# A change to a kernel

A Trainium2 kernel in raw Bass. Each change is traced through the code before it is run; then its result is given, and at the end why.

## The inputs

From the reference program:

~~~python
kernel_name = 'mk_audio_tower_d1_tok_audfeat1024_r4_d98b23'
~~~

The reference program's inputs, by name, type and shape:

~~~text
x: float32 [32, 750, 256]
L0_attn_Wq: float32 [256, 256]
L0_attn_Wk: float32 [256, 256]
L0_attn_Wv: float32 [256, 256]
L0_attn_Wb: float32 [256, 4]
L0_attn_conv_q_w: float32 [256, 4]
L0_attn_conv_k_w: float32 [256, 4]
L0_attn_conv_v_w: float32 [256, 4]
L0_attn_fir_short_w: float32 [4, 64, 3]
L0_attn_fir_long_w: float32 [4, 64, 63]
L0_attn_mlp_w1: float32 [288, 512]
L0_attn_mlp_b1: float32 [512]
L0_attn_mlp_w2: float32 [512, 16]
L0_attn_mlp_b2: float32 [16]
L0_attn_gate_log_temp: float32 [4]
L0_attn_o_norm_w: float32 [64]
L0_attn_Wo: float32 [256, 256]
L0_ffn_proj_w: float32 [6, 256]
L0_ffn_anchors: float32 [6, 6]
L0_ffn_routing_temp: float32 []
L0_ffn_w1: float32 [6, 256, 128]
L0_ffn_w2: float32 [6, 128, 256]
~~~

## The kernel

This version passes the check below. Parts that the changes do not touch are left out, as marked.

~~~python
from contextlib import ExitStack
import concourse.bass as bass
from concourse import mybir
F32 = mybir.dt.float32
ALU = mybir.AluOpType
ACT = mybir.ActivationFunctionType
AX = mybir.AxisListType
P = 128
D = 256
HALF = D // P
SEG, STEP = 256, 2
BLK = 3
T = BLK * P
# ... lines 14 to 20 left out
NE, DE, ND = 6, 128, 6
SC = 32
# ... lines 23 to 29 left out
QT, KBT, KT, KTOK, VTOK = (n * HALF * T for n in range(5))
# ... lines 31 to 36 left out
    def __init__(self, sem, per, primed=1):
        self.sem, self.per, self.primed = sem, per, primed
    def now(self, it, k=None):
        return self.sem, (it + self.primed) * self.per + (self.per if k is None else k)
    def before(self, it, back=1):
# ... lines 42 to 57 left out
    NB = x.shape[0]
# ... lines 59 to 76 left out
        bank = banks()
# ... lines 78 to 111 left out
def first_phase(nc, x, w, shared, v_all, early):
    NB, dram, bank, ident, upper, expanded = (shared[k] for k in ("NB", "dram", "bank", "ident", "upper", "expanded"))
    with ExitStack() as c:
# ... lines 115 to 243 left out
        with nc.Block() as block:
            @block.sync
            def _(sp):
# ... lines 247 to 285 left out
                def load_early(c):
# ... lines 287 to 289 left out
                    elif c <= NE:
# ... lines 291 to 481 left out
            def _(act):
# ... lines 483 to 487 left out
                def exp_scores(n, b):
                    act.wait_ge(*negmax_ready.now(n))
                    act.activation(E[:, b, :], bank[2][:, b * P:(b + 1) * P], ACT.Exp, bias=negmax[:, b:b + 1],
                                   scale=float(D) ** -0.5, accum_out=rs[:, b:b + 1]).then_inc(probs_ready.sem, 1)
# ... lines 492 to 494 left out
                def divide_attn(n, b):
# ... lines 496 to 499 left out
                    act.activation(H[:, b, :], attn_bank[b // 2][:, (b % 2) * D:(b % 2 + 1) * D], ACT.Copy,
                                   scale=rinv[:, b:b + 1]).then_inc(h_ready.sem, 1)
# ... lines 502 to 507 left out
                def exp_beta(n):
                    act.wait_ge(*hvk_ready.now(n))
                    act.wait_ge(*beta_step.before(n))
                    act.activation(eb[:, :].rearrange("p (b h) -> p b h", b=BLK), hvk[:, :, 2 * NH:],
                                   ACT.Exp, scale=-1.0).then_inc(eb_ready.sem, 1)
# ... lines 513 to 525 left out
                def last_tap(n, j):
# ... lines 527 to 529 left out
                    act.activation(Y[:, j, :], proj_bank[j][:, 0:T], ACT.Copy, scale=convw[:, j, CK - 1:CK])\
# ... lines 531 to 794 left out
def early_weights(nc, ctx):
    def sb(name, shape):
        return ctx.enter_context(nc.sbuf_tensor(name, shape, F32))
    return dict(w1g=sb("w1g", [P, HALF, MLP]), w1e=sb("w1e", [P, HALF, NE, DE]),
# ... lines 799 to 808 left out
def third_phase_weights(nc, ctx, early):
# ... lines 810 to 819 left out
    router = sb("router", [P, HALF, SC])
    anchors = sb("anchors", [BLK * SC, BLK, NE])
    rclip = sb("rclip", [P, 1])
    w2e = sb("w2e", [P, NE, D])
    itemp = sb("itemp", [P, NH])
    return dict(first_done=early["first_done"], w1g=w1g, w1s=w1s, b1g=b1g, w2g=w2g, b2g=b2g, fold=fold, wo=wo, onw=onw, router=router, anchors=anchors,
                rclip=rclip, w1e=w1e, w2e=w2e, itemp=itemp)
def load_third_phase_weight(nc, sp, w, tail, n, setup):
# ... lines 828 to 842 left out
    if n == 4:
        sp.wait_ge(setup, ZEROED)
        with nc.allow_non_contiguous_dma(reason="a few columns, once"):
            load(tail["b2g"][0:GO, :], w["mlp_b2"].unsqueeze(1))
            for b in range(BLK):
                load(tail["anchors"][b * SC:b * SC + ND, b, :], w["ffn_anchors"].rearrange("e d -> d e"))
# ... lines 849 to 851 left out
    if n in (6, 7):
        with nc.allow_non_contiguous_dma(reason="a few columns, once"):
            load(tail["router"][:, n - 6, 0:NE], w["ffn_proj_w"][:, (n - 6) * P:(n - 5) * P].rearrange("e p -> p e"))
# ... lines 855 to 859 left out
FIRST_DONE = 16 * (1 + NE + 2)
FACTORS_CLEARED = 3 + 2
NT = 4
CONSTANTS = ZEROED + 2 + NE - 1 + 1
def second_phase(nc, w, shared, v_all, stage, tail, solve, load_packs, load_factors, spent):
    NB, dram, bank, ident, upper, expanded = (shared[k] for k in ("NB", "dram", "bank", "ident", "upper", "expanded"))
    CG = 8
    with ExitStack() as c:
# ... lines 868 to 878 left out
        with nc.Block() as block:
# ... lines 880 to 927 left out
            def _(act):
# ... lines 929 to 940 left out
                def clear(dst, rows, width):
                    act.activation(dst, upper[rows, 0:1].broadcast_to([rows.stop - rows.start, width]), ACT.Copy, scale=0.0)\
                        .then_inc(setup_act, 1)
                def between(g, j):
                    if g == 1 and j == 0:
# ... lines 946 to 948 left out
                        act.activation(tail["r12"][:, 0:NH], tail["s12"][:, 0:NH], ACT.Exp, scale=-1.0).then_inc(setup_act, 1)
# ... lines 950 to 999 left out
            def _(dve):
# ... lines 1001 to 1004 left out
                dve.memset(tail["router"][:, :, NE:], 0.0).then_inc(setup, 1)
                dve.memset(tail["b2g"][:, :], 0.0).then_inc(setup, 1)
                dve.memset(tail["anchors"][:, :, :], 0.0).then_inc(setup, 1)
# ... lines 1008 to 1010 left out
                for e in range(1, NE):
# ... lines 1012 to 1040 left out
def third_phase(nc, w, out, shared, tail, v_all, spent):
    NB, dram, bank, ident, upper = (shared[k] for k in ("NB", "dram", "bank", "ident", "upper"))
    with ExitStack() as c:
# ... lines 1044 to 1050 left out
        w1g, w1s, b1g, w2g, b2g, fold, wo, router, anchors, rclip, w1e, w2e = (
            tail[n] for n in ("w1g", "w1s", "b1g", "w2g", "b2g", "fold", "wo", "router", "anchors", "rclip", "w1e", "w2e"))
# ... lines 1053 to 1058 left out
        S = held[0].take(NH // 2, P)
# ... lines 1060 to 1069 left out
        YT = [held[4].take(HALF, T) for s in range(2)]
        before_e = sb("before_e", [P, NE, NE])
# ... lines 1072 to 1107 left out
        u12b_ready, u12b_copied = signal("u12b_ready", 2), signal("u12b_copied", 2)
# ... lines 1109 to 1117 left out
        mlp_ready, g1_ready = signal("mlp_ready", 4), signal("g1_ready", 4)
# ... lines 1119 to 1133 left out
        yT_ready, yT0_copied, yT1_copied = signal("yT_ready", 2), signal("yT0_copied"), signal("yT1_copied")
        z_ready, q_ready = signal("z_ready"), signal("q_ready")
        match_ready = signal("match_ready")
# ... lines 1137 to 1139 left out
        hid_ready, he_ready = signal("hid_ready", NE), signal("he_ready", NE)
        eo_ready = signal("eo_ready", NE * BLK)
        acc_done = signal("acc_done", NE * BLK)
# ... lines 1143 to 1175 left out
        tail.update(signals=signals, before_e=before_e, minus_half=minus_half,
                    s12=s12, r12=r12, m12=m12, bv=bv, UF=[u.rearrange("p m c -> p (m c)") for u in UF],
                    TL=TL.rearrange("p m d -> p (m d)"), S=S.rearrange("p m d -> p (m d)"))
# ... lines 1179 to 1197 left out
        qT = sb("qT", [BLK * SC, P])
        lg, rank, ex, beats = (sb(f"e{n}", [P, BLK, NE]) for n in range(4))
        we = [sb(f"we{s}", [P, BLK, NE]) for s in range(2)]
        cmp, eqs = (sb(f"c{n}", [P, BLK, NE, NE]) for n in range(2))
        me, se, re = (sb(f"g{n}", [P, BLK]) for n in range(3))
        with nc.Block() as block:
# ... lines 1204 to 1251 left out
            def _(pe):
# ... lines 1253 to 1290 left out
                def inner_d(m, s):
                    return pe.matmul(bank[m // 6][0:DH, (m % 6) * DH:(m % 6 + 1) * DH],
                                     P1B[DH:P, m, :], UF[s][DH:P, m, DH:P], start=True, stop=True, skip_group_check=True)
                def merge_c_first(n):
                    pe.wait_ge(*u12_copied.now(n))
                    for m in range(NM // 2):
                        mm = inner_c(m)
                    mm.then_inc(p1b_ready.sem, 1)
                def merge_cd(n, s):
                    pe.wait_ge(*p1b_copied.now(n, 1))
                    for m in range(NM // 2):
                        md = inner_d(m, s)
                        mc = inner_c(m + NM // 2)
                    md.then_inc(u12b_ready.sem, 1)
                    mc.then_inc(p1b_ready.sem, 1)
                def merge_d_last(n, s):
                    pe.wait_ge(*p1b_copied.now(n))
                    for m in range(NM // 2, NM):
                        mm = inner_d(m, s)
                    mm.then_inc(u12b_ready.sem, 1)
                def kb_state(n, s, b):
                    kbT = chans(pa[s], KBT)
                    cols = slice(b * P, (b + 1) * P)
                    pe.wait_ge(*s_copied.now(n, b))
                    for hh in range(NH // 2):
                        mm = pe.matmul(bank[0][:, hh * P:(hh + 1) * P], kbT[:, hh, cols], S[:, hh, :], start=True, stop=True)
                    mm.then_inc(r_ready.sem, 1)
                def q_state(n, s, b):
                    qT = chans(pa[s], QT)
                    cols = slice(b * P, (b + 1) * P)
                    pe.wait_ge(*d_ready.now(n, b))
                    for hh in range(NH // 2):
                        pe.matmul(bank[1][:, hh * P:(hh + 1) * P], qT[:, hh, cols], S[:, hh, :],
                                  start=(hh == 0), stop=False, skip_group_check=True)
# ... lines 1325 to 1334 stand in the diff
                        wide = 2 if h else 1
                        right = R[:, h, :] if b else VB[:, h, :]
                        mm = pe.matmul(bank[2][:, (h + 1 - wide) * DH:(h + 1) * DH], UF[s][:, even_heads_first(b, h), :],
                                       right.unsqueeze(1).broadcast_to([P, wide, DH]), start=True, stop=True,
                                       skip_group_check=True)
                    mm.then_inc(w_ready.sem, 1)
                def state_update(n, s, b):
                    ktok = toks(pa[s], KTOK)
                    pe.wait_ge(*w_copied.now(n, b + 1))
                    for hh in range(NH // 2):
                        mm = pe.matmul(bank[2][:, D + hh * P:D + (hh + 1) * P], ktok[:, b, hh * P:(hh + 1) * P],
                                       W[:, 2 * hh:2 * hh + 2, :].rearrange("p h d -> p (h d)"), start=True, stop=True)
                    mm.then_inc(s_ready.sem, 1)
                def outputs(n, b):
                    pe.wait_ge(*w_copied.now(n, b + 1))
                    for h in range(NH):
                        mm = pe.matmul(bank[1][:, h * DH:(h + 1) * DH], ATM[:, even_heads_first(b, h), 0:P], W[:, h, :],
                                       start=(b == 0 and h == 0), stop=True, skip_group_check=True)
                    mm.then_inc(o_ready.sem, 1)
                def transpose_stats(it):
                    if it:
                        pe.wait_ge(*h2_ready.before(it))
                    else:
                        pe.wait_ge(*mean_ready.now(it))
                    pe.wait_ge(*std_ready.now(it))
                    for b in range(BLK):
                        mm = pe.transpose(bank[5][0:2 * GATE_S, b * P:(b + 1) * P], SGM[:, b, :, :].rearrange("p q s -> p (q s)"),
                                          ident[:, :])
                    mm.then_inc(sgT_ready.sem, 1)
                def gate_x(it, s, m):
                    if m == 0:
                        pe.wait_ge(*mean_ready.now(it))
                    elif m == 1:
                        pe.wait_ge(*sgT_copied.now(it))
# ... lines 1369 to 1380 left out
                    pe.wait_ge(*g1_ready.now(it))
                    for m in range(MC):
                        mm = pe.matmul(bank[4][m * SC:(m + 1) * SC, 0:T], w2g[:, m, :], GH[:, m, :],
                                       start=True, stop=True, skip_group_check=True)
                    mm.then_inc(gate_ready.sem, 1)
                def fold_gate(it):
                    pe.wait_ge(*gate_copied.now(it))
                    for b in range(BLK):
                        mm = pe.matmul(bank[4][:, T + b * GO:T + (b + 1) * GO], GL[:, b * P:(b + 1) * P], fold[:, :],
                                       start=True, stop=True, skip_group_check=True)
                    mm.then_inc(logits_ready.sem, 1)
                def transpose_mixture(it, s):
                    pe.wait_ge(*on_ready.now(it))
                    for a in range(HALF):
                        for b in range(BLK):
                            m = b * NH + a * 2
                            mm = pe.transpose(bank[5 - a][:, b * P:(b + 1) * P],
                                              DL[s][:, m:m + 2, :].rearrange("p m d -> p (m d)"), ident[:, :])
                        mm.then_inc(onT_ready.sem, 1)
                def project_out(it):
                    pe.wait_ge(*onT1_copied.now(it))
                    for b in range(BLK):
                        for a in range(HALF):
                            mm = pe.matmul((bank[5], bank[4])[b // 2][:, (b % 2) * D:(b % 2 + 1) * D], ONT[:, a, b * P:(b + 1) * P],
                                           wo[:, a, :], start=(a == 0), stop=(a == HALF - 1))
                    mm.then_inc(wo_ready.sem, 1)
                def transpose_y(e):
                    pe.wait_ge(*y_ready.now(e))
                    for a in range(HALF):
                        for b in range(BLK):
                            mm = pe.transpose(bank[(2, 6)[a]][:, b * P:(b + 1) * P],
                                              y[:, b * D + a * P:b * D + (a + 1) * P], ident[:, :])
                        mm.then_inc(yT_ready.sem, 1)
                def route(e, s):
# ... lines 1415 to 1426 stand in the diff
                        pe.wait_ge(*he_ready.now(e, k))
                    for a in range(HALF):
                        mm = pe.matmul(bank[6][:, 0:T], w1e[:, a, k, :], YT[s][:, a, :], start=(a == 0), stop=(a == HALF - 1))
                    mm.then_inc(hid_ready.sem, 1)
                def expert_out(e, k, b):
                    if b == 0 and k == NE - 1:
                        pe.wait_ge(*he_ready.now(e, k + 1))
                    if b == 0:
                        pe.wait_ge(*(acc_done.now(e, BLK * (k - 1) + 2) if k else acc_done.now(e - 1, BLK * (NE - 1) + 2)))
                    elif b == 2:
                        pe.wait_ge(*(acc_done.now(e, BLK * k) if k else acc_done.now(e - 1, BLK * NE)))
                    pe.matmul(expert_bank(b), HE[k % 2][:, b * P:(b + 1) * P], w2e[:, k, :], start=True, stop=True)\
                        .then_inc(eo_ready.sem, 1)
                def step(i):
                    n, it, e, f = i, i - 1, i - 2, i - 3
                    if 0 <= f < NB:
                        expert_out(f, 2, 1)
                        expert_out(f, 2, 2)
                    if 0 <= n < NB:
                        products(n, n % 2, 0)
                    if 0 <= f < NB:
                        hidden(f, f % 2, 4)
                    if 0 <= e < NB:
                        transpose_mixture(e, e % 2)
                    if 0 <= f < NB:
                        expert_out(f, 3, 0)
                        expert_out(f, 3, 1)
                    if 0 <= n < NB:
                        products(n, n % 2, 1)
                    if 0 <= e < NB:
                        project_out(e)
                    if 0 <= f < NB:
                        expert_out(f, 3, 2)
                    if 0 <= n < NB:
                        products(n, n % 2, 2)
                    if 0 <= f < NB:
                        hidden(f, f % 2, 5)
                    if 0 <= it < NB:
                        transpose_stats(it)
                        gate_x(it, it % 2, 0)
                    if 0 <= n < NB:
                        merge_a(n)
                    if 0 <= f < NB:
                        expert_out(f, 4, 0)
                        expert_out(f, 4, 1)
                    if 0 <= it < NB:
                        gate_x(it, it % 2, 1)
                        gate_s(it, 0)
                    if 0 <= n < NB:
                        merge_b(n, n % 2)
                    if 0 <= f < NB:
                        expert_out(f, 4, 2)
                    if 0 <= it < NB:
# ... lines 1480 to 1491 stand in the diff
                        expert_out(f, 5, 1)
# ... lines 1493 to 1499 stand in the diff
                        updates(n, n % 2, 0)
# ... lines 1501 to 1513 stand in the diff
                    if 0 <= n < NB:
                        kb_state(n, n % 2, 1)
                    if 0 <= e < NB:
                        hidden(e, e % 2, 1)
                        expert_out(e, 0, 0)
                        expert_out(e, 0, 1)
                    if 0 <= n < NB:
                        q_state(n, n % 2, 1)
                        updates(n, n % 2, 1)
                    if 0 <= e < NB:
                        expert_out(e, 0, 2)
                        hidden(e, e % 2, 2)
                    if 0 <= n < NB:
                        state_update(n, n % 2, 1)
                        outputs(n, 1)
                    if 0 <= e < NB:
                        expert_out(e, 1, 0)
                        expert_out(e, 1, 1)
                        expert_out(e, 1, 2)
                    if 0 <= n < NB:
                        kb_state(n, n % 2, 2)
                    if 0 <= e < NB:
                        hidden(e, e % 2, 3)
                    if 0 <= n < NB:
                        updates(n, n % 2, 2)
                        q_state(n, n % 2, 2)
                    if 0 <= e < NB:
                        expert_out(e, 2, 0)
                    if 0 <= n < NB:
                        outputs(n, 2)
                for i in range(NB + 3):
                    step(i)
            @block.scalar
            def _(act):
# ... lines 1548 to 1551 left out
                def copy_kk(n, k):
                    e = (k % 2) * (NM // 2) + (k // 2) * 2
                    act.wait_ge(*masked.now(n, k + 1))
                    act.activation(ATM[:, e:e + 2, P + SC:], bank[k % 2][:, :].rearrange("p (m c) -> p m c", m=2)[:, :, P + SC:],
                                   ACT.Copy, scale=-1.0).then_inc(kk_copied.sem, 1)
# ... lines 1557 to 1562 left out
                def gelu_expert(e, k):
                    act.wait_ge(*hid_ready.now(e, k + 1))
                    act.wait_ge(*(eo_ready.now(e, BLK * (k - 1)) if k > 1 else eo_ready.now(e - 1, BLK * (NE - 1 + k))))
                    act.activation(HE[k % 2][:, :], bank[6][:, 0:T], ACT.Gelu_apprx_tanh).then_inc(he_ready.sem, 1)
                def copy_mixture(e, a):
                    act.wait_ge(*onT_ready.now(e, a + 1))
                    copy(ONT[:, a, :], bank[5 - a][:, 0:T]).then_inc((onT0_copied, onT1_copied)[a].sem, 1)
                def deviations(it):
                    act.wait_ge(*vmax_ready.now(it))
                    for q in range(2):
                        ins = act.activation(statistics(1, q), var[:, :, :].rearrange("p r (b h) -> p r b h", b=BLK), ACT.Sqrt)
                    ins.then_inc(std_ready.sem, 1)
                def copy_stats(it):
                    act.wait_ge(*sgT_ready.now(it))
                    copy(SGT[0:2 * GATE_S, :], bank[5][0:2 * GATE_S, 0:T]).then_inc(sgT_copied.sem, 1)
                def copy_merge_a(n):
                    act.wait_ge(*p1_ready.now(n))
                    copy(P1[SC:2 * SC, :, :], blocks(0, slice(SC, 2 * SC), SC))
                    copy(P1[3 * SC:P, :, :], blocks(1, slice(3 * SC, P), SC)).then_inc(p1_copied.sem, 1)
                def copy_merge_b(n):
                    uf = UF[n % 2]
                    act.wait_ge(*u12_ready.now(n))
                    copy(uf[0:SC, :, SC:2 * SC], blocks(0, slice(0, SC), SC))
                    copy(TL[SC:2 * SC, :, 0:SC], blocks(0, slice(SC, 2 * SC), SC))
                    copy(uf[2 * SC:3 * SC, :, 3 * SC:P], blocks(1, slice(2 * SC, 3 * SC), SC)).then_inc(u12_copied.sem, 1)
                def copy_merge_c(n, half):
                    act.wait_ge(*p1b_ready.now(n, half + 1))
                    copy(P1B[DH:P, half * 6:half * 6 + 6, :], blocks(half, slice(DH, P), DH)).then_inc(p1b_copied.sem, 1)
                def copy_merge_d(n, half):
                    act.wait_ge(*u12b_ready.now(n, half + 1))
                    copy(UF[n % 2][0:DH, half * 6:half * 6 + 6, DH:P], blocks(half, slice(0, DH), DH)).then_inc(u12b_copied.sem, 1)
                def copy_yT(e, a):
                    act.wait_ge(*yT_ready.now(e, a + 1))
                    copy(YT[e % 2][:, a, :], bank[(2, 6)[a]][:, 0:T]).then_inc((yT0_copied, yT1_copied)[a].sem, 1)
                def copy_gate(it):
                    act.wait_ge(*gate_ready.now(it))
                    act.activation(GL[:, :], bank[4][:, 0:T], ACT.Identity, bias=b2g[:, 0:1]).then_inc(gate_copied.sem, 1)
                def exp_gate(it):
                    act.wait_ge(*lg_ready.now(it))
# ... lines 1602 to 1608 stand in the diff
                def squares(it):
                    act.wait_ge(*mix_step.now(it))
                    act.activation(ta[:, :], DL[it % 2][:, :, :].rearrange("p m d -> p (m d)"), ACT.Square).then_inc(sq_ready.sem, 1)
                def step(i):
                    n, it, e, f = i, i - 1, i - 2, i - 3
                    if 0 <= f < NB:
                        gelu_expert(f, 3)
                        gelu_expert(f, 4)
                    if 0 <= n < NB:
                        copy_kk(n, 0)
                        copy_kk(n, 1)
                    if 0 <= e < NB:
                        copy_mixture(e, 0)
                        copy_mixture(e, 1)
                    if 0 <= it < NB:
                        deviations(it)
                    if 0 <= n < NB:
                        copy_kk(n, 2)
                        copy_kk(n, 3)
                    if 0 <= it < NB:
                        copy_stats(it)
                    if 0 <= n < NB:
                        copy_kk(n, 4)
                        copy_kk(n, 5)
                        copy_merge_a(n)
                    if 0 <= f < NB:
                        gelu_expert(f, 5)
                    if 0 <= it < NB:
                        gelu_gate(it, 0)
# ... lines 1638 to 1665 stand in the diff
                    if 0 <= e < NB:
                        gelu_expert(e, 2)
                    if 0 <= it < NB:
                        squares(it)
                    if 0 <= n < NB:
                        copy_update(n, 2)
                for i in range(NB + 3):
                    step(i)
            @block.vector
            def _(dve):
                def mask(n, k):
                    e = (k % 2) * (NM // 2) + (k // 2) * 2
                    dve.wait_ge(*qk_ready.now(n, k + 1))
                    dve.tensor_tensor(ATM[:, e:e + 2, 0:P], bank[k % 2][:, :].rearrange("p (m c) -> p m c", m=2)[:, :, 0:P],
                                      upper[:, 0:P].unsqueeze(1).broadcast_to([P, 2, P]), ALU.mult).then_inc(masked.sem, 1)
                def transpose_diagonal(n, s, rows, cols, pair):
                    dve.wait_ge(*uf_loaded[s].now(pair))
                    dve.wait_ge(*p1b_copied.before(n))
                    return dve.transpose(TL[rows * SC:(rows + 1) * SC, :, cols * SC:(cols + 1) * SC],
                                         UF[s][rows * SC:(rows + 1) * SC, :, rows * SC:(rows + 1) * SC])
                def pair_stats(r, j, values):
                    return dve.bn_stats(ST[:, r, j, :], values[:, 2 * j:2 * j + 2, :].rearrange("p m d -> p d m"))
                def filter_stats(s, j):
                    b, h = divmod(2 * j, NH)
                    return dve.bn_stats(ST[:, 1, j, :], filtered(s)[:, b, h:h + 2, :].rearrange("p h d -> p d h"))
                def input_stats(n, j):
                    s = n % 2
                    dve.wait_ge(*pb_loaded[s].now(n // 2))
                    dve.wait_ge(*fl_loaded[s].now(n // 2))
                    pair_stats(0, j, heads(pb[s], PF))
                    filter_stats(s, j)
                    pair_stats(3, j, heads(pa[s], VTOK))
                def remainder(n, b):
                    dve.wait_ge(*r_ready.now(n, b))
                    dve.tensor_tensor(R[:, :, :], VB[:, b * NH:(b + 1) * NH, :],
                                      bank[0][:, 0:D].rearrange("p (h d) -> p h d", h=NH), ALU.subtract).then_inc(r_copied.sem, 1)
                def state(n, b):
                    dve.wait_ge(*s_ready.now(n, b + 1))
                    for odd in range(2):
                        rows = slice(odd * DH, (odd + 1) * DH)
                        new = bank[2][rows, D:].rearrange("p (m c) -> p m c", c=P)[:, :, rows]
                        if b == 0:
                            ins = dve.tensor_copy(S[rows, :, rows], new)
                        else:
                            ins = dve.tensor_tensor(S[rows, :, rows], S[rows, :, rows], new, ALU.add)
                    ins.then_inc(s_copied.sem, 1)
# ... lines 1712 to 1749 left out
                                          WT[:, :, r:r + 1].rearrange("p (b h) r -> p b h r", b=BLK).broadcast_to([P, BLK, NH, DH]),
                                          ALU.mult).then_inc(mix_step.sem, 1)
                def mix_add(it, s, step, other):
                    dve.wait_ge(*mix_step.now(it, step))
                    dve.tensor_tensor(DL[s][:, :, :], DL[s][:, :, :], other, ALU.add).then_inc(mix_step.sem, 1)
                def mean_squares(it):
                    dve.wait_ge(*sq_ready.now(it))
                    dve.tensor_reduce(s12[:, :], ta[:, :].rearrange("p (m d) -> p m d", d=DH), AX.X, ALU.add).then_inc(ss_ready.sem, 1)
                    dve.wait_ge(*ss_ready.now(it))
                    dve.tensor_scalar(m12[:, :], s12[:, :], 1.0 / DH, 1e-5, ALU.mult, ALU.add).then_inc(ms_ready.sem, 1)
                def normed_mixture(it, s):
                    dve.wait_ge(*rr_ready.now(it))
                    dve.tensor_tensor(DL[s][:, :, :], DL[s][:, :, :], r12[:, :].unsqueeze(2).broadcast_to([P, NM, DH]), ALU.mult)\
                        .then_inc(on_ready.sem, 1)
                def residual(it, s):
                    ha = HA[s][:, :, :].rearrange("p b n -> p (b n)")
                    dve.wait_ge(*wo_ready.now(it))
                    dve.wait_ge(*hf_loaded.now(it))
                    dve.wait_ge(*out_stored.before(it, 2))
                    dve.tensor_tensor(ha[:, 0:2 * D], hf[:, 0:2 * D], bank[5][:, :], ALU.add)
                    dve.tensor_tensor(ha[:, 2 * D:], hf[:, 2 * D:], bank[4][:, 0:D], ALU.add).then_inc(h2_ready.sem, 1)
                    dve.wait_ge(*h2_ready.now(it))
                    for b in range(BLK):
                        ins = dve.bn_stats(bst[:, b, :], HA[s][:, b, :])
                    ins.then_inc(bst_ready.sem, 1)
                    dve.wait_ge(loaded, 1)
                    dve.wait_ge(*bst_ready.now(it))
                    for b in range(BLK):
                        ins = dve.bn_aggr(bmv[:, b, :], bst[:, b, :])
                    ins.then_inc(bmv_ready.sem, 1)
                    dve.wait_ge(*bmv_ready.now(it))
                    dve.tensor_scalar(bv[:, :], bmv[:, :, 1], 1e-5, None, ALU.add).then_inc(veps_ready.sem, 1)
                def second_norm(e, b):
                    dve.wait_ge(*rstd_ready.now(e))
                    dve.tensor_scalar(y[:, b * D:(b + 1) * D], HA[e % 2][:, b, :], bmv[:, b, 0:1], br[:, b:b + 1],
# ... lines 1785 to 1791 stand in the diff
                    dve.wait_ge(*route_step.now(e, 1))
                    other = lg[:, :, :].unsqueeze(2).broadcast_to([P, BLK, NE, NE])
                    own = lg[:, :, :].unsqueeze(3).broadcast_to([P, BLK, NE, NE])
                    dve.tensor_tensor(cmp[:, :, :, :], other, own, ALU.is_gt)
                    dve.tensor_tensor(eqs[:, :, :, :], other, own, ALU.is_equal)
                    dve.tensor_reduce(me[:, :], lg[:, :, :], AX.X, ALU.max).then_inc(route_step.sem, 1)
                    dve.wait_ge(*route_step.now(e, 2))
                    dve.tensor_tensor(eqs[:, :, :, :], eqs[:, :, :, :], before_e[:, :, :].unsqueeze(1).broadcast_to([P, BLK, NE, NE]), ALU.mult)\
                        .then_inc(route_step.sem, 1)
                    dve.tensor_tensor(rank[:, :, :], lg[:, :, :], me[:, :].unsqueeze(2).broadcast_to([P, BLK, NE]), ALU.subtract)\
                        .then_inc(lr_ready.sem, 1)
                def keep_best(e):
                    dve.wait_ge(*route_step.now(e, 3))
                    dve.tensor_tensor(cmp[:, :, :, :], cmp[:, :, :, :], eqs[:, :, :, :], ALU.add).then_inc(route_step.sem, 1)
                    dve.wait_ge(*route_step.now(e, 4))
                    dve.tensor_reduce(beats[:, :, :], cmp[:, :, :, :], AX.X, ALU.add).then_inc(route_step.sem, 1)
                    dve.wait_ge(*route_step.now(e, 5))
                    dve.tensor_scalar(lg[:, :, :], beats[:, :, :], 1.5, None, ALU.is_lt).then_inc(route_step.sem, 1)
                def routing_weights(e, s):
                    dve.wait_ge(*er_ready.now(e))
                    dve.wait_ge(*route_step.now(e, 6))
                    dve.tensor_tensor(ex[:, :, :], ex[:, :, :], lg[:, :, :], ALU.mult).then_inc(we_step.sem, 1)
                    dve.wait_ge(*we_step.now(e, 1))
                    dve.tensor_reduce(se[:, :], ex[:, :, :], AX.X, ALU.add).then_inc(we_step.sem, 1)
                    dve.wait_ge(*we_step.now(e, 2))
                    dve.reciprocal(re[:, :], se[:, :]).then_inc(we_step.sem, 1)
                    dve.wait_ge(*we_step.now(e, 3))
                    dve.tensor_tensor(we[s][:, :, :], ex[:, :, :], re[:, :].unsqueeze(2).broadcast_to([P, BLK, NE]), ALU.mult)\
                        .then_inc(we_step.sem, 1)
                def add_expert(e, k, b):
                    s = e % 2
                    if k == 0:
                        dve.wait_ge(*we_step.now(e, 4))
                    else:
                        dve.wait_ge(*acc_done.now(e, BLK * (k - 1) + b + 1))
                    dve.wait_ge(*eo_ready.now(e, BLK * k + max(b + 1, 2)))
                    dve.scalar_tensor_tensor(out=HA[s][:, b, :], in0=expert_bank(b),
                                             scalar=we[s][:, b, k:k + 1], in1=HA[s][:, b, :], op0=ALU.mult, op1=ALU.add)\
                        .then_inc(acc_done.sem, 1)
# ... lines 1831 to 1844 left out
                def step(i):
                    n, it, e, f = i, i - 1, i - 2, i - 3
                    if 0 <= f < NB:
                        add_expert(f, 2, 1)
# ... lines 1849 to 1862 left out
                    if 0 <= f < NB:
                        add_expert(f, 2, 2)
                    if 0 <= it < NB:
                        delta_stats(it, 4)
                    if 0 <= f < NB:
                        add_expert(f, 3, 0)
                    if 0 <= n < NB:
                        mask(n, 2)
                    if 0 <= it < NB:
                        delta_stats(it, 5)
                    if 0 <= f < NB:
                        add_expert(f, 3, 1)
                    if 0 <= it < NB:
                        branch_statistics(it)
                    if 0 <= n < NB:
                        mask(n, 3)
                    if 0 <= e < NB:
                        residual(e, e % 2)
                    if 0 <= n < NB:
                        mask(n, 4)
                        mask(n, 5)
                    if 0 <= f < NB:
                        add_expert(f, 3, 2)
                    if 0 <= n < NB:
                        transpose_diagonal(n, n % 2, 0, 0, n // 2).then_inc(tdiag_ready.sem, 1)
                    if 0 <= f < NB:
                        add_expert(f, 4, 0)
                    if 0 <= n < NB:
                        input_stats(n, 0)
                        input_stats(n, 1)
                    if 0 <= f < NB:
                        add_expert(f, 4, 1)
                    if 0 <= n < NB:
                        input_stats(n, 2)
                        input_stats(n, 3)
                    if 0 <= e < NB:
                        second_norm(e, 0)
                        second_norm(e, 1)
                        second_norm(e, 2)
                    if 0 <= n < NB:
                        input_stats(n, 4)
# ... lines 1904 to 1949 stand in the diff
                        add_expert(e, 1, 0)
                        add_expert(e, 1, 1)
                    if 0 <= n < NB:
                        remainder(n, 2)
                        delta_out(n, n % 2, 1)
                    if 0 <= e < NB:
                        add_expert(e, 1, 2)
                    if 0 <= it < NB:
                        mean_squares(it)
                    if 0 <= n < NB:
                        delta_out(n, n % 2, 2)
                    if 0 <= e < NB:
                        add_expert(e, 2, 0)
                    if 0 <= it < NB:
                        normed_mixture(it, it % 2)
                for i in range(NB + 3):
                    step(i)
            @block.gpsimd
            def _(pool):
                def inverse_std(e):
                    pool.wait_ge(*veps_ready.now(e))
                    pool.tensor_tensor(br[:, :], bv[:, :], minus_half[:, 0:BLK], ALU.pow).then_inc(rstd_ready.sem, 1)
                def scale_v(n):
                    pack = pa[n % 2]
                    if n > 1:
                        pool.wait_ge(*y_ready.now(n - 2))
                    pool.wait_ge(*pa_loaded[n % 2].now(n // 2))
                    pool.wait_ge(*r_copied.before(n))
                    pool.tensor_tensor(VB[:, :, :], heads(pack, VTOK),
                                       pack[:, VBS:VBS + NM].unsqueeze(2).broadcast_to([P, NM, DH]), ALU.mult)\
                        .then_inc(vb_ready.sem, 1)
                def weigh_fir(it):
                    pool.wait_ge(*wt_step.now(it))
                    pool.tensor_tensor(ta[:, :].rearrange("p (m d) -> p m d", d=DH), heads(pb[it % 2], PF),
# ... lines 1984 to 2005 left out
_FFN = ["proj_w", "anchors", "routing_temp", "w1", "w2"]
# ... lines 2007 to 2025 left out
~~~

## The check

Each version is built for the chip and then run in the instruction-level simulator with its race detector on. The run must end, and the outputs must be finite and agree with the reference within bounds. A version can fail by a data race, a semaphore race, a deadlock, NaN or inf, wrong values, a read of memory that it has not written, or a refusal by the build. The simulator fills memory that was never written with NaN and refuses most reads of bytes that still belong to an earlier tile.

## Change 1, to the kernel above

~~~diff
--- before.py
+++ after.py
@@ -1325,10 +1325,7 @@
                 def updates(n, s, b):
                     if b == 0:
                         pe.wait_ge(*vb_ready.now(n))
-                        if n > 1:
-                            pe.wait_ge(*yT0_copied.now(n - 2))
-                        else:
-                            pe.wait_ge(*u12b_copied.now(n))
+                        pe.wait_ge(*u12b_copied.now(n))
                     else:
                         pe.wait_ge(*r_copied.now(n, b))
                     for h in reversed(range(NH)):
@@ -1415,12 +1412,12 @@
                     pe.wait_ge(*yT1_copied.now(e))
                     for a in range(HALF):
                         for b in range(BLK):
-                            mm = pe.matmul(bank[5][b * SC:(b + 1) * SC, 0:P], router[:, a, :], YT[s][:, a, b * P:(b + 1) * P],
+                            mm = pe.matmul(bank[6][b * SC:(b + 1) * SC, T:T + P], router[:, a, :], YT[s][:, a, b * P:(b + 1) * P],
                                            start=(a == 0), stop=(a == HALF - 1), skip_group_check=True)
                     mm.then_inc(z_ready.sem, 1)
                 def match_anchors(e):
                     pe.wait_ge(*q_ready.now(e))
-                    pe.matmul(bank[5][:, P:P + BLK * NE], qT[:, :], anchors[:, :, :].rearrange("p b e -> p (b e)"),
+                    pe.matmul(bank[5][:, T:T + BLK * NE], qT[:, :], anchors[:, :, :].rearrange("p b e -> p (b e)"),
                               start=True, stop=True, skip_group_check=True).then_inc(match_ready.sem, 1)
                 def hidden(e, s, k):
                     if k:
@@ -1480,12 +1477,16 @@
                         gate_x(it, it % 2, 2)
                     if 0 <= f < NB:
                         expert_out(f, 5, 0)
+                    if 0 <= e < NB:
+                        transpose_y(e)
                     if 0 <= n < NB:
                         merge_c_first(n)
                     if 0 <= it < NB:
                         gate_x(it, it % 2, 3)
                     if 0 <= n < NB:
                         merge_cd(n, n % 2)
+                    if 0 <= e < NB:
+                        route(e, e % 2)
                     if 0 <= it < NB:
                         gate_s(it, 1)
                     if 0 <= f < NB:
@@ -1493,7 +1494,7 @@
                     if 0 <= n < NB:
                         merge_d_last(n, n % 2)
                     if 0 <= e < NB:
-                        transpose_y(e)
+                        match_anchors(e)
                     if 0 <= it < NB:
                         gate_out(it)
                     if 0 <= n < NB:
@@ -1501,13 +1502,9 @@
                     if 0 <= it < NB:
                         fold_gate(it)
                     if 0 <= e < NB:
-                        route(e, e % 2)
+                        hidden(e, e % 2, 0)
                     if 0 <= n < NB:
                         state_update(n, n % 2, 0)
-                    if 0 <= e < NB:
-                        hidden(e, e % 2, 0)
-                        match_anchors(e)
-                    if 0 <= n < NB:
                         outputs(n, 0)
                     if 0 <= f < NB:
                         expert_out(f, 5, 2)
@@ -1602,7 +1599,7 @@
                     act.activation(WT[:, :, :], L[:, :, :], ACT.Exp).then_inc(wexp_ready.sem, 1)
                 def squash(e):
                     act.wait_ge(*z_ready.now(e))
-                    act.activation(qT[:, :], bank[5][0:BLK * SC, 0:P], ACT.Tanh, scale=1.0 / 0.3).then_inc(q_ready.sem, 1)
+                    act.activation(qT[:, :], bank[6][0:BLK * SC, T:T + P], ACT.Tanh, scale=1.0 / 0.3).then_inc(q_ready.sem, 1)
                 def exp_routes(e):
                     act.wait_ge(*lr_ready.now(e))
                     act.activation(ex[:, :, :], rank[:, :, :], ACT.Exp).then_inc(er_ready.sem, 1)
@@ -1638,28 +1635,30 @@
                         gelu_gate(it, 1)
                     if 0 <= n < NB:
                         copy_merge_b(n)
+                    if 0 <= e < NB:
+                        copy_yT(e, 0)
+                        copy_yT(e, 1)
+                    if 0 <= n < NB:
                         copy_merge_c(n, 0)
                         copy_merge_c(n, 1)
                         copy_merge_d(n, 0)
+                    if 0 <= e < NB:
+                        squash(e)
                     if 0 <= it < NB:
                         gelu_gate(it, 2)
                         gelu_gate(it, 3)
                     if 0 <= n < NB:
                         copy_merge_d(n, 1)
-                    if 0 <= e < NB:
-                        copy_yT(e, 0)
-                        copy_yT(e, 1)
                     if 0 <= it < NB:
                         copy_gate(it)
                     if 0 <= n < NB:
                         copy_update(n, 0)
                     if 0 <= e < NB:
-                        squash(e)
+                        exp_routes(e)
                     if 0 <= it < NB:
                         exp_gate(it)
                     if 0 <= e < NB:
                         gelu_expert(e, 0)
-                        exp_routes(e)
                         gelu_expert(e, 1)
                     if 0 <= n < NB:
                         copy_update(n, 1)
@@ -1785,7 +1784,7 @@
                                       ALU.subtract, ALU.mult).then_inc(y_ready.sem, 1)
                 def routing_logits(e):
                     dve.wait_ge(*match_ready.now(e))
-                    dve.scalar_tensor_tensor(out=lg[:, :, :].rearrange("p b e -> p (b e)"), in0=bank[5][:, P:P + BLK * NE],
+                    dve.scalar_tensor_tensor(out=lg[:, :, :].rearrange("p b e -> p (b e)"), in0=bank[5][:, T:T + BLK * NE],
                                              scalar=-float(ND), in1=rclip[:, 0:1].broadcast_to([P, BLK * NE]),
                                              op0=ALU.add, op1=ALU.mult).then_inc(route_step.sem, 1)
                 def rank_routes(e):
@@ -1904,46 +1903,44 @@
                     if 0 <= f < NB:
                         add_expert(f, 4, 2)
                     if 0 <= n < NB:
+                        input_stats(n, 5)
                         solve_columns(n)
                     if 0 <= f < NB:
                         add_expert(f, 5, 0)
                         add_expert(f, 5, 1)
+                    if 0 <= e < NB:
+                        routing_logits(e)
+                        rank_routes(e)
+                        keep_best(e)
                     if 0 <= it < NB:
                         gate_logits(it)
+                    if 0 <= e < NB:
+                        routing_weights(e, e % 2)
+                    if 0 <= it < NB:
                         gate_weights(it)
+                    if 0 <= n < NB:
+                        state(n, 0)
+                    if 0 <= it < NB:
                         weigh(it, it % 2, 2)
-                    if 0 <= n < NB:
-                        state(n, 0)
-                    if 0 <= e < NB:
-                        routing_logits(e)
-                    if 0 <= n < NB:
-                        input_stats(n, 5)
-                    if 0 <= e < NB:
-                        rank_routes(e)
                     if 0 <= n < NB:
                         delta_out(n, n % 2, 0)
                         remainder(n, 1)
+                    if 0 <= f < NB:
+                        add_expert(f, 5, 2)
                     if 0 <= it < NB:
                         weigh(it, it % 2, 1)
                     if 0 <= e < NB:
-                        keep_best(e)
-                    if 0 <= f < NB:
-                        add_expert(f, 5, 2)
+                        add_expert(e, 0, 0)
+                        add_expert(e, 0, 1)
                     if 0 <= it < NB:
                         dve.wait_ge(*fsw_ready.now(it))
                         mix_add(it, it % 2, 1, ta[:, :].rearrange("p (m d) -> p m d", d=DH))
-                    if 0 <= e < NB:
-                        routing_weights(e, e % 2)
+                    if 0 <= n < NB:
+                        state(n, 1)
+                    if 0 <= e < NB:
+                        add_expert(e, 0, 2)
                     if 0 <= it < NB:
                         mix_add(it, it % 2, 3, tc_[:, :, :])
-                    if 0 <= e < NB:
-                        add_expert(e, 0, 0)
-                        add_expert(e, 0, 1)
-                    if 0 <= n < NB:
-                        state(n, 1)
-                    if 0 <= e < NB:
-                        add_expert(e, 0, 2)
-                    if 0 <= it < NB:
                         dve.wait_ge(*vw_ready.now(it))
                         mix_add(it, it % 2, 4, tb[:, :].rearrange("p (m d) -> p m d", d=DH))
                     if 0 <= e < NB:
~~~

### Trace

1. Hunks in order.
   - `updates`: block 0 drops `yT0_copied.now(n - 2)` and always waits for `u12b_copied.now(n)`; it writes bank 2.
   - `route`: output moves from `bank[5][..., 0:P]` to `bank[6][..., T:T + P]`, columns 384 to 511. `match_anchors`: bank 5 columns 128:146 become 384:402.
   - PE `step`: `transpose_y(e)` moves before `merge_c_first`, `route` after `merge_cd`, `match_anchors` after `merge_d_last` and before `gate_out`; `hidden(e, e % 2, 0)` comes before `state_update`.
   - `squash`: reads bank 6 at T.
   - ACT `step`: `copy_yT` moves before `copy_merge_c`, `squash` before `gelu_gate(it, 2)`, `exp_routes` before `exp_gate`.
   - `routing_logits`: reads bank 5 at T.
   - DVE `step`: routing, `state`, `weigh`, `add_expert` and `input_stats(n, 5)` are reordered.

2. `updates`, bank 2. The removed wait kept block 0 off bank 2 until `copy_yT(e, 0)` had read the transposed y. Is that still so? In step i=2 (n=2, e=0) PE now issues `transpose_y(0)`, later `route(0)`, whose first line is `pe.wait_ge(*yT1_copied.now(e))`. ACT issues `copy_yT(e, 0)` before `copy_yT(e, 1)`, and the Trainium skill on TensorE calls ACT's queue strict FIFO. The wait on `u12b_copied.now(n)` is met only by `copy_merge_d(n, 1)`, later still on ACT. Bank 2 is released by the time `updates` writes it. For n = 0 or 1 there is no e, and the old code had the same wait.

3. `transpose_y` earlier, banks 2 and 6.
   - Bank 2 at i=2: the last users are block 2 of `updates(1, ...)`, released by `w_copied.now(n, b + 1)` in `outputs(1, 2)`, and `state_update(1, ..., 1)`, read by `state(1, 1)` and released by `s_copied.now(n, b)` in `kb_state(1, ..., 2)`. Both waits precede on PE.
   - Bank 6 at i=3 (e=1, f=0): `hidden(0, 0, 5)` is read by `gelu_expert(0, 5)`. `expert_out(0, 5, 0)` waits for `he_ready.now(e, k + 1)`, count 6, just before `transpose_y(1)`. That reader has finished.
   - Drain steps with n >= NB keep these waits, since both belong to e and f. If YT is one buffer for both s, its last reader `hidden(f, 5)` has finished by the same `he_ready` count.

4. `route` in bank 6. It writes columns 384:512, 512 fp32 in all, so within 2 KiB. `yT1_copied` shows bank 6 read out. `squash` reads it after `z_ready`. The next writer, `hidden(e, e % 2, 0)` in 0:T, follows `match_anchors`, which waits for `q_ready`. Rows 0:96 and 128 columns match qT `[BLK * SC, P]`. Bank 6 has no open access pair.

5. `match_anchors` in bank 5, columns 384:402. Who else uses bank 5 then?
   - `transpose_stats` writes bank 5; `gate_x(it, s, 1)` waits for `sgT_copied`, the release of that bank. That wait is not needed for the x operand of `gate_x`, so it points to gate block m=1 landing in bank 5. The body of `gate_x` that names the bank (1369 to 1380) is left out.
   - Supporting counts: banks 0 and 1 hold products and merges, 2 holds y and then updates, 6 holds hidden, and `expert_bank` needs two banks apart from these (b=0,1 share one, from `max(b + 1, 2)` and the `acc_done` counts). Four gate blocks of T=384 columns, one bank each, thus fit by alternating over 4 and 5. `gate_out` writes bank 4 only after `g1_ready.now(it)`, all four gelus.
   - The old `match_anchors` and `route` wrote bank 5 after `gate_out`, hence behind `g1_ready` count 4. That wait no longer stands in front.

6. Run i=3 (n=3, it=2, e=1, f=0). PE order: `gate_x(2, 0, 3)`, `merge_cd`, `route(1)`, `gate_s(2, 1)`, `expert_out(0, 5, 1)`, `merge_d_last`, `match_anchors(1)`, `gate_out(2)`. ACT order: `copy_merge_d(3, 0)`, `squash(1)`, `gelu_gate(2, 2)`, `gelu_gate(2, 3)`.
   - `match_anchors(1)` waits only for `q_ready.now(1)`, raised by `squash(1)`. The last PE wait before it is `p1b_copied.now(n)`, raised by `copy_merge_c(3, 1)`; that copy comes before `gelu_gate(2, 2)` and `gelu_gate(2, 3)` on ACT, as does `copy_yT(1, 1)`, which raises the `yT1_copied` of `route(1)`.
   - `gelu_gate(2, 3)` stands after `squash(1)` on ACT and must wait for the end of the gate block in `gate_s(2, 1)`. Neither it nor `gelu_gate(2, 2)` is ordered against `match_anchors(1)`: PE can write while ACT reads 0:T of bank 5.

7. Do the disjoint columns 0:384 and 384:402 close it? The Trainium skill on PSUM says they do not: a TensorE write and a ScalarE read in one bank and quadrant at once is a collision, even at disjoint columns. The match writes all 128 partitions, so every quadrant meets. `start=True` itself is harmless to the sums, because `gate_s(2, 1)` has already issued on PE and nothing accumulates in that bank afterwards.

8. Earlier trips: at i=2 (e=0, it=1) the same pair arises, so it starts with the first item when NB > 1. At i=NB+1 it=NB, so there is no gate and no conflict.

9. Later readers of bank 5: `routing_logits(e)` waits for `match_ready`. The next PE write of bank 5, `transpose_mixture`, waits for `on_ready`, raised by `normed_mixture` later on DVE. That side is ordered against the match.

10. Deadlock check. `copy_yT` needs `transpose_y`, which needs `second_norm`, earlier on DVE. `squash` needs `route`, after `merge_cd`, which needs `copy_merge_c(n, 0)`, before `squash`. `exp_routes` needs `rank_routes`, which needs the match, already issued. `routing_weights` needs `exp_routes`, behind `copy_update(n, 0)`, fed by `updates(n, 0)`. `expert_out(e, 0, 0)` needs `acc_done` of `add_expert(f, 5, 1)`, and `expert_out(e, 0, 2)` that of `add_expert(f, 5, 2)`, both placed ahead on DVE. No cycle appears in printed lines.

11. DVE order: `lg` passes through `route_step` counts 1 to 6 as before; `input_stats(n, 5)` carries its own load waits. Nothing is read before it is written.

12. Weighing: the only open place is bank 5, where the match matmul lost the `g1_ready` wait and runs beside the last gate gelus. That gate blocks sit in bank 5 is inferred, since the naming line is hidden, but the `sgT_copied` wait, the old order and the bank count agree. The forecast is a PSUM bank conflict between PE and ACT.

Verdict before the run: it fails with a data race (chance of passing: 20 in 100).

### Result

The version failed with a data race.

~~~text
PsumBankConflict: PSUM bank conflict (core 0): Activation READ(bank5) and the earlier PE WRITE(bank5) both use PSUM bank 5, partitions 0-31, and nothing orders them: the earlier instruction is PE instruction #5012 and engine Activation is only synchronized with PE instructions through #5005.
Prior Instruction I-14995 :  PE Matmult wait:S[q_ready]>=2 out=[dt.float32@bank5_set+384:[[512, 128], [1, 18]]] in=[dt.float32@anchors_set:[[18, 96], [1, 18]], dt.float32@qT_set:[[128, 96], [1, 128]]] start_tensor_calc=True stop_tensor_calc=True tile_size=(128, 128) tile_position=(0, 0)  update:S[match_ready]++1
Current Instruction I-23109 : ACT Activation wait:S[mlp_ready]>=12 out=[dt.float32@v_all_set+22656:[[24576, 128], [1, 384]]] in=[dt.float32@bank5_set:[[512, 128], [1, 384]], dt.float32@b1g_set+3:[[4, 128], [1, 1]], 1, 0] func=ActivationFunctionType.Gelu  update:S[g1_ready]++1
~~~

## Trying a fix

Steps 6 to 8 found it. The prior PE line's `q_ready`>=2 and columns +384 are `match_anchors(0)`; the current ACT line's `mlp_ready`>=12, (1 + 1) * 4 + 4, is `gelu_gate(1, 3)` reading bank 5. Placing the match behind `gate_out`'s `g1_ready.now(it)` supplies the order.

~~~diff
--- before.py
+++ after.py
@@ -1494,8 +1494,8 @@
                     if 0 <= n < NB:
                         merge_d_last(n, n % 2)
+                    if 0 <= it < NB:
+                        gate_out(it)
                     if 0 <= e < NB:
                         match_anchors(e)
-                    if 0 <= it < NB:
-                        gate_out(it)
                     if 0 <= n < NB:
                         updates(n, n % 2, 0)
~~~

`gate_out(it)` waits for all four gate gelus, so the match write follows their reads of bank 5. `squash(e)` stands before those gelus on ACT, and no gelu needs the match, so no cycle appears. `hidden(e, e % 2, 0)` still follows the match and its `q_ready` wait, which protects bank 6. Steps without `it` have no gate reader. The remaining risk is a second fault in left-out DVE bodies whose calls were reordered. Chance of passing: 87 in 100.

The patched version passed the check.

The run confirms that with `gate_out(it)` ahead of the match the check passes; the patched version was not run on a chip. It cures the fault and keeps the early `transpose_y` and `route`. It gives up only the match ahead of `gate_out`. A guarded `g1_ready` wait before the match would order it too. "no gelu needs the match" holds for the gate gelus: `gelu_expert(e, 0)` waits for `hidden(e, e % 2, 0)`, issued after it. "`squash(e)` stands before those gelus on ACT" holds only for `gelu_gate(it, 2)` and `gelu_gate(it, 3)`: the first two gate gelus stand ahead of `squash(e)` and need neither it nor the match, so there is still no cycle.

## Why change 1 failed

The rule, from the Trainium skill on PSUM, is that bank and quadrant count, not columns. In the passing kernel `route` and `match_anchors` came after `gate_out(it)`, whose `pe.wait_ge(*g1_ready.now(it))` covered them without a `g1_ready` wait of their own. On a chip, overlap would raise `PSUM_COLLISION` and could give the gelu wrong data (not run), so harm is real.

The trace in hindsight. Steps 5 to 8 decided it, and step 8 named the first trip, which the message bears out. Step 5 inferred the gate block's bank because the naming lines are left out; the message settles bank 5 for the fourth block, `gelu_gate(it, 3)`, and leaves the banks of the others unnamed. Step 3's "YT is one buffer for both s" rests on the unseen behaviour of `held[4].take`, and step 5's banks for `expert_bank` on a count; neither bears on the failure. Step 3's reason for the drain steps is wrong for bank 2: the waits in `outputs` and `kb_state` belong to n, not to e or f, and they still cover `transpose_y` because they stand in an earlier step. The trace named no second fault, and the patched version showed none.

To carry over. When a PE write moves ahead of another PE block, list the waits in that block that had covered it, and check every pending access by another engine, read or write, to the same PSUM bank and quadrant even where the columns are disjoint.
